# DLRM embedding lookup, pairwise feature interaction and top perceptron

A Trainium2 kernel in raw Bass, and a series of changes to it. Each change is traced through the code, then its result is given.

The kernel works through the batch in groups of 256 samples, each split into two tiles of 128. GPSIMD gathers the rows of 17 large tables by indirect DMA, while nine small tables are held in SBUF as a high and a low part and looked up by one-hot matmuls. The Tensor engine transposes gathered rows for `ET`, forms gram matrices in the two `psG` banks and runs the three perceptron layers, and the Scalar and Vector engines empty PSUM and prepare operands. Every engine but GPSIMD walks the same step list from `steps_of`, and `place_fills` assigns the fills of five `psB` banks in that order. All order between engines comes from counted semaphores.

## The inputs

The reference program's inputs, by name, type and shape:

~~~text
r_dense_output: float32 [2048, 128]
ids: int32 [2048, 26]
tbl_0: float32 [12500, 128]
tbl_1: float32 [1250, 128]
tbl_2: float32 [12500, 128]
tbl_3: float32 [1000, 128]
tbl_4: float32 [125000, 128]
tbl_5: float32 [12500, 128]
tbl_6: float32 [1250, 128]
tbl_7: float32 [1250, 128]
tbl_8: float32 [1250, 128]
tbl_9: float32 [1000, 128]
tbl_10: float32 [12500, 128]
tbl_11: float32 [1250, 128]
tbl_12: float32 [1000, 128]
tbl_13: float32 [1250, 128]
tbl_14: float32 [1000, 128]
tbl_15: float32 [1250, 128]
tbl_16: float32 [12500, 128]
tbl_17: float32 [12500, 128]
tbl_18: float32 [1000, 128]
tbl_19: float32 [1250, 128]
tbl_20: float32 [1000, 128]
tbl_21: float32 [1250, 128]
tbl_22: float32 [1000, 128]
tbl_23: float32 [1250, 128]
tbl_24: float32 [1000, 128]
tbl_25: float32 [1250, 128]
W_top1: float32 [607, 512]
b_top1: float32 [512]
W_top2: float32 [512, 256]
b_top2: float32 [256]
W_top3: float32 [256, 1]
~~~

## The kernel

This version passes the check below.

~~~python
import concourse.bass as bass
from concourse import mybir
from contextlib import ExitStack
P = 128
D = 128
GROUP = 4
DUO = 2 * P
HOT_TABLES = ((1000, 8), (1250, 1))
ROWS_P = 125
def dlrm_program(nc, dense_pairs, dense_rows, gather_idx, hot_idx, gathered, small, W1_dense, W1_pairs,
                 b1, W2, b2, w3, out):
    f32, f32r, i32 = mybir.dt.float32, mybir.dt.float32r, mybir.dt.int32
    ALU = mybir.AluOpType
    ACT = mybir.ActivationFunctionType
    batch = out.shape[0]
    DUOS = batch // DUO
    NG, NS = len(gathered), len(small)
    F = 1 + NG + NS
    PAIR = 2
    M = PAIR * (F - 1)
    LANE = P // 2
    MT = LANE + M
    H1, H2 = W1_dense.shape[-1], W2.shape[-1]
    M1, M2 = H1 // P, H2 // P
    PARTS = M1 + M2 + 1
    TILES = 2 * DUOS
    T_GROUPS = TILES * NG // 4
    SLOTS = 5
    G_SIZE = 8
    G_FILLS = DUO // GROUP // G_SIZE
    TILE_J = P // GROUP
    DUO_J = DUO // GROUP
    TILE_FILLS = TILE_J // G_SIZE
    ET_RING = 3
    RING = 4
    ID_RING = 3
    SPREAD_P = ROWS_P // 16 * 16
    BANKS = 5
    TABLE_K = [table.shape[0] // ROWS_P for table in small]
    TABLE_BASE = [sum(TABLE_K[:t]) for t in range(NS)]
    K_KINDS = sorted(set(TABLE_K))
    ROW_BASE = {k: sum(x for x in K_KINDS if x < k) for k in K_KINDS}
    CHUNK_K = 4
    CHUNK_LIST = []
    for t, k in enumerate(TABLE_K):
        pieces = -(-k // CHUNK_K)
        ends = [k * (i + 1) // pieces for i in range(pieces)]
        CHUNK_LIST += [(t, start, end - start) for start, end in zip([0] + ends, ends)]
    CHUNKS = len(CHUNK_LIST)
    HOT_FILLS = -(-NS // 2)
    HEAD_IDS = {1: 1, 3: 2, 5: 3, 7: 4}
    FILL_FIRST = [min(c for c in range(CHUNKS) if CHUNK_LIST[c][0] // 2 == i) for i in range(HOT_FILLS)]
    FILL_LAST = [max(c for c in range(CHUNKS) if CHUNK_LIST[c][0] // 2 == i) for i in range(HOT_FILLS)]
    FIRST = -(-2 * NG // 4) * 4
    KP = 3
    PAIRS = KP * P
    COLUMNS = [range(c, min(c + 4, F)) for c in range(1, F, 4)]
    BLOCKS = [range(1, 3), range(3, 5)] + COLUMNS[1:]
    block_base, rows_so_far = {}, 0
    for block in BLOCKS:
        block_base[block] = rows_so_far
        rows_so_far += len(block) * block[-1]
    assert rows_so_far == PAIRS
    def columns(d):
        return [("C", d, b) for b in range(len(COLUMNS))]
    def splits(d):
        return [("split", d, kp) for kp in range(KP)]
    def parts(d):
        return [("part", d, p) for p in range(PARTS)]
    HALVES = range(2 * DUOS + 1)
    WEIGHT = {"gram": 3, "hot": 2, "C": 1, "split": 1, "part": 4}
    def spread(steps, among):
        total, passed, placed, mixed = sum(WEIGHT[x[0]] for x in among), 0, 0, []
        for x in among:
            mixed.append(x)
            passed += WEIGHT[x[0]]
            while placed < len(steps) and (placed + 1) * total <= passed * (len(steps) + 1):
                mixed.append(steps[placed])
                placed += 1
        return mixed + steps[placed:]
    def turns_of(h):
        return [("T", n) for n in range(T_GROUPS) if 4 * n // NG == h]
    def steps_of(h):
        d, late = divmod(h, 2)
        grams = [("gram", (h - 1) // 2, (h - 1) % 2 * TILE_FILLS + i) for i in range(TILE_FILLS)] if h else []
        if h == TILES:
            rest = parts(DUOS - 2)[M1:]
            return (rest[:1] + grams[:2] + rest[1:2] + grams[2:] + rest[2:] + columns(DUOS - 1) +
                    splits(DUOS - 1) + parts(DUOS - 1))
        turns = turns_of(h)
        hots = [("hot", d + late, c) for c in range(CHUNKS)] if d + late < DUOS else []
        if h == 0:
            return hots[:5] + spread(turns, hots[5:])
        hots = hots[:CHUNKS // 2] if late else hots[CHUNKS // 2:]
        steps = []
        for i in range(TILE_FILLS):
            steps += grams[i:i + 1] + hots[i:i + 1]
        left = hots[TILE_FILLS:]
        if late:
            after = spread(left, parts(d - 1)[:M1]) if d else left
        elif d:
            turned = columns(d - 1) + splits(d - 1)
            after = spread(left, (parts(d - 2)[M1:] if d >= 2 else []) + turned)
        else:
            after = left
        return spread(turns, steps + after)
    STEPS = [step for h in HALVES for step in steps_of(h)]
    def hot_fill(d, c):
        return ("hot", d, FILL_FIRST[CHUNK_LIST[c][0] // 2])
    def place_fills():
        ends = {hot_fill(*step[1:]) if step[0] == "hot" else step: i for i, step in enumerate(STEPS)}
        ended, used, filled, places = [-1] * BANKS, [0] * BANKS, [0] * BANKS, {}
        for i, step in enumerate(STEPS):
            if step[0] == "gram" or (step[0] == "hot" and step[2] not in FILL_FIRST):
                continue
            bank = min(range(BANKS), key=lambda x: ended[x])
            assert ended[bank] < i
            filled[bank] += step[0] != "hot"
            places[step] = (bank, used[bank], filled[bank])
            used[bank] += 1
            ended[bank] = ends[step]
        return places
    PLACE = place_fills()
    def feature_and_tile(n, i):
        return (4 * n + i) % NG, (4 * n + i) // NG
    def gram_number(d, i):
        return d * G_FILLS + i
    def chunk_number(d, c):
        return d * CHUNKS + c
    ctx = ExitStack()
    with ctx:
        def sb(name, shape, dt):
            return ctx.enter_context(nc.sbuf_tensor(name, shape, dt))
        def pb(name, shape, dt):
            return ctx.enter_context(nc.psum_tensor(name, shape, dt))
        def sem(name):
            return ctx.enter_context(nc.semaphore(name))
        def sems(name, n):
            return [sem(f"{name}{i}") for i in range(n)]
        E = sb("E", [P, SLOTS, 4, D], f32)
        ET = sb("ET", [P, ET_RING, TILE_J, 2, F, PAIR], f32)
        tab_hi = sb("tab_hi", [P, sum(TABLE_K), D], f32r)
        tab_lo = sb("tab_lo", [P, sum(TABLE_K), D], f32r)
        one_hot = sb("one_hot", [P, RING, CHUNK_K, DUO], f32r)
        gidx = sb("gidx", [P, TILES * NG], i32)
        oidx = sb("oidx", [P, ID_RING, 2, DUO], i32)
        row_int = sb("row_int", [P, sum(K_KINDS)], i32)
        ident = sb("ident", [P, P], f32)
        second = sb("second", [P, 1], f32)
        S = sb("S", [P, F - 1, 2, DUO_J], f32)
        ZH = sb("ZH", [P, KP * H1 + 2 * H1], f32)
        U = ZH[:, M1 * DUO:M1 * DUO + GROUP * PAIRS].rearrange("p (v r) -> p v r", v=GROUP)
        h1 = ZH[:, 0:M1 * DUO].rearrange("p (m n) -> p m n", m=M1)
        Zp = sb("Zp", [P, 2, KP, DUO], f32r)
        Zp_hi, Zp_lo = Zp[:, 0], Zp[:, 1]
        w1p_hi, w1p_lo = sb("w1p_hi", [P, KP, H1], f32r), sb("w1p_lo", [P, KP, H1], f32r)
        Zd = sb("Zd", [P, DUO], f32)
        dense = sb("dense", [P, 2, DUO], f32)
        w1d_hi, w1d_lo = sb("w1d_hi", [P, H1], f32r), sb("w1d_lo", [P, H1], f32r)
        Zd_hi, Zd_lo = sb("Zd_hi", [P, DUO], f32r), sb("Zd_lo", [P, DUO], f32r)
        h2 = sb("h2", [P, M2, DUO], f32)
        w2 = sb("w2", [P, M1, H2], f32)
        w3s = sb("w3s", [P, M2], f32)
        b1s, b2s = sb("b1s", [P, M1], f32), sb("b2s", [P, M2], f32)
        Y = sb("Y", [1, DUO], f32)
        psB = [pb(f"psB{i}", [P, 512], f32) for i in range(BANKS)]
        psR = pb("psR", [P, 512], f32)
        psG = [pb(f"psG{i}", [P, 512], f32) for i in range(2)]
        raw_ET = ET[:, ET_RING - 1].rearrange("p j h f s -> p (j h f s)")
        raw_S, raw_w2 = S[:, :, :, :].rearrange("p f a j -> p (f a j)"), w2[:, :, :].rearrange("p k n -> p (k n)")
        raw_places = [(raw_ET, 0), (raw_ET, 1), (raw_ET, 2), (ZH, 0), (ZH, 1),
                      (raw_S, 0), (raw_S, 1), (raw_w2, 0), (raw_S[:, 2 * TABLE_K[0] * D:], 0)]
        def raw_table(h):
            tile, i = raw_places[h]
            return tile[0:ROWS_P, i * TABLE_K[h] * D:(i + 1) * TABLE_K[h] * D]
        def table_rows(tab, h):
            return tab[0:ROWS_P, TABLE_BASE[h]:TABLE_BASE[h] + TABLE_K[h]].rearrange("p k d -> p (k d)")
        raw_w1p = ZH[:, 0:KP * H1].rearrange("p (k n) -> p k n", k=KP)
        raw_w1d = ZH[:, KP * H1:].rearrange("p (a n) -> p a n", a=2)
        gidx_in = sems("gidx_in", 2)
        dense_in = sems("dense_in", 2)
        Zd_in = sem("Zd_in")
        oidx_in = sems("oidx_in", ID_RING)
        dense_out = sem("dense_out")
        table_in = sems("table_in", NS)
        w1d_in, w1p_in, weights_in = sem("w1d_in"), sem("w1p_in"), sem("weights_in")
        gathered_in = sems("gathered_in", SLOTS)
        Y_out = sem("Y_out")
        zeroed, ident_ready, row_id_ready = sem("zeroed"), sem("ident_ready"), sem("row_id_ready")
        row_int_ready, second_ready = sem("row_int_ready"), sem("second_ready")
        hi_ready, lo_ready = sem("hi_ready"), sem("lo_ready")
        w1d_ready, w1_hi_ready, w1_lo_ready = sem("w1d_ready"), sem("w1_hi_ready"), sem("w1_lo_ready")
        w1d_hi_ready, w1d_lo_ready = sem("w1d_hi_ready"), sem("w1d_lo_ready")
        Zd_hi_ready, Zd_lo_ready = sem("Zd_hi_ready"), sem("Zd_lo_ready")
        Zp_hi_ready = sem("Zp_hi_ready")
        bank_full, bank_out = sems("bank_full", BANKS), sems("bank_out", BANKS)
        G_full, G_first, G_out = sems("G_full", 2), sems("G_first", 2), sems("G_out", 2)
        G_cleared = sem("G_cleared")
        hot_full, hot_used = sems("hot_full", RING), sems("hot_used", RING)
        def wait_count(eng, sem_, count):
            if count > 0:
                eng.wait_ge(sem_, count)
        def wait_full(eng, fill):
            bank, _, filled = PLACE[fill]
            eng.wait_ge(bank_full[bank], filled)
            return psB[bank], bank_out[bank]
        def wait_empty(eng, fill):
            bank, used, _ = PLACE[fill]
            wait_count(eng, bank_out[bank], used)
            return psB[bank], bank_full[bank]
        def wait_out(eng, fill):
            bank, used, _ = PLACE[fill]
            eng.wait_ge(bank_out[bank], used + 1)
        def load_oidx(queue, n):
            d, first = n // HOT_FILLS, n % HOT_FILLS * 2
            many = min(2, NS - first)
            queue.dma_start(oidx[:, n % ID_RING, 0:many].rearrange("p t n -> p (t n)"),
                            hot_idx[d, first * DUO:(first + many) * DUO].partition_broadcast(P)
                            ).then_inc(oidx_in[n % ID_RING], 16)
        def load_next_oidx(queue, n):
            if n >= ID_RING:
                d, fill = divmod(n - ID_RING, HOT_FILLS)
                m = chunk_number(d, FILL_LAST[fill])
                queue.wait_ge(hot_full[m % RING], m // RING + 1)
            load_oidx(queue, n)
        block = ctx.enter_context(nc.Block())
        @block.gpsimd
        def _(pool):
            for k in K_KINDS:
                nc.gpsimd.iota(row_int[:, ROW_BASE[k]:ROW_BASE[k] + k], pattern=[[1, k]], base=0,
                               channel_multiplier=k).then_inc(row_int_ready, 1)
            nc.gpsimd.memset(ident[:, :], 0.0).then_inc(zeroed, 1)
            pool.wait_ge(zeroed, 1)
            nc.gpsimd.affine_select(out=ident[:, :], in_=ident[:, :], compare_op=ALU.not_equal,
                                    fill=1.0, base=0, pattern=[[-1, P]],
                                    channel_multiplier=1).then_inc(ident_ready, 1)
            pool.wait_ge(ident_ready, 1)
            pool.wait_ge(gidx_in[0], 16)
            for n in range(T_GROUPS):
                if n == FIRST // 4:
                    pool.wait_ge(gidx_in[1], 16)
                if n >= SLOTS:
                    wait_full(pool, ("T", n - SLOTS))
                for i in range(4):
                    nc.gpsimd.indirect_dma_start(
                        E[:, n % SLOTS, i, :], None, gathered[feature_and_tile(n, i)[0]],
                        bass.IndirectOffsetOnAxis(ap=gidx[:, 4 * n + i:4 * n + i + 1], axis=0),
                    ).then_inc(gathered_in[n % SLOTS], 16)
        @block.sync
        def _(sp):
            def load_dense(d):
                sp.dma_start(dense[:, d % 2], dense_pairs[d]).then_inc(dense_in[d % 2], 16)
            def load_table(h):
                rows = small[h].rearrange("(p k) d -> p (k d)", k=TABLE_K[h])
                for part in (slice(0, SPREAD_P), slice(SPREAD_P, ROWS_P)):
                    sp.dma_start(raw_table(h)[part], rows[part]).then_inc(table_in[h], 16)
            def store_rows(d):
                wait_out(sp, ("part", d, PARTS - 1))
                sp.dma_start(out[d * DUO:(d + 1) * DUO].rearrange("(a n) o -> a (n o)", a=1),
                             Y[:, :]).then_inc(Y_out, 16)
            sp.dma_start(gidx[:, 0:FIRST], gather_idx[:, 0:FIRST]).then_inc(gidx_in[0], 16)
            load_oidx(sp, 0)
            for h in range(NS):
                load_table(h)
                if h == 2:
                    load_dense(0)
                if h in HEAD_IDS:
                    load_next_oidx(sp, HEAD_IDS[h])
            sp.dma_start(gidx[:, FIRST:], gather_idx[:, FIRST:]).then_inc(gidx_in[1], 16)
            load_dense(1)
            def load_weights():
                sp.wait_ge(lo_ready, NS)
                sp.dma_start(raw_w1d, W1_dense.rearrange("a p n -> p a n")).then_inc(w1d_in, 16)
                sp.dma_start(raw_w1p, W1_pairs.rearrange("(k p) n -> p k n", k=KP)).then_inc(w1p_in, 16)
                sp.dma_start(w2[:, :, :], W2.rearrange("(k p) n -> p k n", p=P)).then_inc(weights_in, 16)
                sp.dma_start(b1s[:, :], b1).then_inc(weights_in, 16)
                sp.dma_start(b2s[:, :], b2).then_inc(weights_in, 16)
                sp.dma_start(w3s[:, :], w3).then_inc(weights_in, 16)
                sp.dma_start(Zd[:, :], dense_rows[0]).then_inc(Zd_in, 16)
            for h in HALVES:
                for step in steps_of(h):
                    if step == ("hot", 0, FILL_LAST[HOT_FILLS + 1 - ID_RING]):
                        load_weights()
                    elif step[0] == "gram" and step[2] == G_FILLS - 1 and step[1] + 2 < DUOS:
                        sp.wait_ge(dense_out, step[1] + 1)
                        load_dense(step[1] + 2)
                    elif step[0] == "part" and step[2] == PARTS - 1:
                        store_rows(step[1])
            sp.wait_ge(Y_out, 16 * DUOS)
        @block.tensor
        def _(pe):
            def turn_gathered(n):
                pe.wait_ge(gathered_in[n % SLOTS], 64 * (n // SLOTS + 1))
                bank, full = wait_empty(pe, ("T", n))
                for i in range(4):
                    turned = nc.tensor.transpose(bank[:, i * P:(i + 1) * P],
                                                 E[:, n % SLOTS, i, :], ident[:, :])
                turned.then_inc(full, 1)
            def hot_chunk(d, c):
                m, bank = chunk_number(d, c), psB[PLACE[hot_fill(d, c)][0]]
                t, k0, many = CHUNK_LIST[c]
                if c in FILL_FIRST:
                    wait_empty(pe, hot_fill(d, c))
                if d == 0 and k0 == 0:
                    pe.wait_ge(hi_ready, t + 1)
                pe.wait_ge(hot_full[m % RING], m // RING + 1)
                for tab in (tab_hi, tab_lo):
                    if d == 0 and k0 == 0 and tab is tab_lo:
                        pe.wait_ge(lo_ready, t + 1)
                    for i in range(many):
                        product = nc.tensor.matmul(
                            bank[:, t % 2 * DUO:(t % 2 + 1) * DUO], tab[0:ROWS_P, TABLE_BASE[t] + k0 + i, :],
                            one_hot[0:ROWS_P, m % RING, i, :],
                            start=(k0 + i == 0 and tab is tab_hi),
                            stop=(k0 + i == TABLE_K[t] - 1 and tab is tab_lo))
                product.then_inc(hot_used[m % RING], 1)
            def wait_ET(tile):
                last = {}
                for fill in ([("T", n) for n in range(tile * NG // 4, ((tile + 1) * NG - 1) // 4 + 1)] +
                             [("hot", tile // 2, c) for c in FILL_FIRST]):
                    bank, used, _ = PLACE[fill]
                    last[bank] = max(last.get(bank, 0), used + 1)
                for bank, count in last.items():
                    pe.wait_ge(bank_out[bank], count)
                pe.wait_ge(dense_out, tile // 2 + 1)
            def gram_fill(d, i):
                g, tile = gram_number(d, i), 2 * d + i // TILE_FILLS
                if i % TILE_FILLS == 0:
                    wait_ET(tile)
                wait_count(pe, G_out[g % 2], g // 2)
                for a in range(G_SIZE):
                    j = i % TILE_FILLS * G_SIZE + a
                    for q in range(GROUP // PAIR):
                        two = ET[:, tile % ET_RING, j, q].rearrange("p f s -> p (f s)")
                        gram = nc.tensor.matmul(psG[g % 2][q * LANE:q * LANE + M, a * M:(a + 1) * M],
                                                two[:, 0:M], two[:, PAIR:], start=True, stop=True)
                gram.then_inc(G_full[g % 2], 1)
            def turn_columns(d, b):
                if b == 0:
                    for g in (gram_number(d, G_FILLS - 2), gram_number(d, G_FILLS - 1)):
                        pe.wait_ge(G_out[g % 2], g // 2 + 1)
                bank, full = wait_empty(pe, ("C", d, b))
                for i, c in enumerate(COLUMNS[b]):
                    turned = nc.tensor.transpose(bank[0:DUO_J, i * P:i * P + MT], S[0:MT, c - 1, d % 2, :],
                                                 ident[0:MT, 0:MT])
                turned.then_inc(full, 1)
            def turn_pairs(d, kp):
                if kp == 0:
                    last = {}
                    for b in range(len(COLUMNS)):
                        bank, used, _ = PLACE["C", d, b]
                        last[bank] = used + 1
                    for bank, count in last.items():
                        pe.wait_ge(bank_out[bank], count)
                bank, full = wait_empty(pe, ("split", d, kp))
                for v in range(GROUP):
                    turned = nc.tensor.transpose(bank[:, v * DUO_J:(v + 1) * DUO_J],
                                                 U[0:DUO_J, v, kp * P:(kp + 1) * P], ident[0:DUO_J, 0:DUO_J])
                turned.then_inc(full, 1)
            def perceptron_part(d, p):
                bank, full = wait_empty(pe, ("part", d, p))
                def written(other):
                    wait_out(pe, ("part", d, other))
                if p < M1:
                    cols = slice(p * P, (p + 1) * P)
                    if p == 0:
                        pe.wait_ge(Zd_lo_ready, d + 1)
                    for w, z in ((w1d_hi, Zd_hi), (w1d_hi, Zd_lo), (w1d_lo, Zd_hi)):
                        nc.tensor.matmul(bank[:, 0:DUO], w[:, cols], z[:, :],
                                         start=(w is w1d_hi and z is Zd_hi), stop=False)
                    for kp in range(KP):
                        if p == 0:
                            wait_out(pe, ("split", d, kp))
                        for w, z in ((w1p_hi, Zp_hi), (w1p_hi, Zp_lo), (w1p_lo, Zp_hi)):
                            layer = nc.tensor.matmul(bank[:, 0:DUO], w[:, kp, cols], z[:, kp, :],
                                                     start=False, stop=(kp == KP - 1 and w is w1p_lo))
                elif p < M1 + M2:
                    cols = slice((p - M1) * P, (p - M1 + 1) * P)
                    for q in range(M1):
                        if p == M1:
                            written(q)
                        layer = nc.tensor.matmul(bank[:, 0:DUO], w2[:, q, cols], h1[:, q, :],
                                                 start=(q == 0), stop=(q == M1 - 1))
                else:
                    for q in range(M2):
                        written(M1 + q)
                        layer = nc.tensor.matmul(bank[0:1, 0:DUO], w3s[:, q:q + 1], h2[:, q, :],
                                                 start=(q == 0), stop=(q == M2 - 1))
                layer.then_inc(full, 1)
            pe.wait_ge(ident_ready, 1)
            for h in HALVES:
                if h == 1:
                    pe.wait_ge(G_cleared, 2)
                if h == 3:
                    pe.wait_ge(weights_in, 16 * 4)
                    pe.wait_ge(w1d_lo_ready, 1)
                    pe.wait_ge(w1_lo_ready, 1)
                for step in steps_of(h):
                    if step[0] == "T":
                        turn_gathered(step[1])
                    elif step[0] == "hot":
                        hot_chunk(step[1], step[2])
                    elif step[0] == "gram":
                        gram_fill(step[1], step[2])
                    elif step[0] == "C":
                        turn_columns(*step[1:])
                    elif step[0] == "split":
                        turn_pairs(*step[1:])
                    elif step[0] == "part":
                        perceptron_part(*step[1:])
        def gram_samples(g, q):
            return psG[g % 2][0:MT, 0:G_SIZE * M].rearrange("p (a f s) -> p f a s", a=G_SIZE, s=PAIR)[:, :, :, q]
        def gram_rows(d, i):
            return S[0:MT, :, d % 2, i * G_SIZE:(i + 1) * G_SIZE]
        def on_scalar(b):
            return b % 2 == 0
        def empty_columns(eng, d, b):
            bank, emptied = wait_full(eng, ("C", d, b))
            for block in BLOCKS:
                if block[0] not in COLUMNS[b]:
                    continue
                n, high, base = len(block), block[-1], block_base[block]
                at = block[0] - COLUMNS[b][0]
                turned = bank[0:DUO_J, at * P:(at + n) * P].rearrange(
                    "p (c h f s) -> p h s f c", c=n, h=2, s=PAIR)[:, :, :, 0:high]
                rows = U[0:DUO_J, :, base:base + n * high].rearrange("p (h s) (f c) -> p h s f c", h=2, c=n)
                copied = nc.scalar.copy(rows, turned) if eng is nc.scalar else nc.vector.tensor_copy(rows, turned)
            copied.then_inc(emptied, 1)
        def pairs_as_rows(d, kp):
            return psB[PLACE["split", d, kp][0]][:, 0:DUO]
        def empty_part(eng, d, p):
            bank, emptied = wait_full(eng, ("part", d, p))
            if p == PARTS - 1:
                if d:
                    eng.wait_ge(Y_out, 16 * d)
                done = nc.scalar.copy(Y[:, :], bank[0:1, 0:DUO])
            else:
                bias = b1s[:, p:p + 1] if p < M1 else b2s[:, p - M1:p - M1 + 1]
                dst = h1[:, p, :] if p < M1 else h2[:, p - M1, :]
                if eng is nc.scalar:
                    done = nc.scalar.activation(dst, bank[:, 0:DUO], ACT.Relu, bias=bias)
                else:
                    done = nc.vector.tensor_scalar(dst, bank[:, 0:DUO], bias, 0.0, ALU.add, ALU.max)
            done.then_inc(emptied, 1)
        @block.scalar
        def _(act):
            def round_table(h):
                act.wait_ge(table_in[h], 32)
                nc.scalar.copy(table_rows(tab_hi, h), raw_table(h)).then_inc(hi_ready, 1)
            def round_W1():
                act.wait_ge(w1p_in, 16)
                nc.scalar.copy(w1p_hi[:, :, :], raw_w1p).then_inc(w1_hi_ready, 1)
                act.wait_ge(w1d_ready, 1)
                nc.scalar.copy(w1d_hi[:, :], raw_w1d[:, 0, :]).then_inc(w1d_hi_ready, 1)
            def features(tile, f, n):
                return ET[:, tile % ET_RING].rearrange("p j h f s -> p f j h s")[:, f:f + n]
            def empty_gathered(n):
                bank, emptied = wait_full(act, ("T", n))
                if 4 * n % (2 * NG) < 4:
                    place_dense(4 * n // (2 * NG))
                for tile in sorted({feature_and_tile(n, i)[1] for i in range(4)}):
                    places = [i for i in range(4) if feature_and_tile(n, i)[1] == tile]
                    i, many = places[0], len(places)
                    copied = nc.scalar.copy(
                        features(tile, 1 + feature_and_tile(n, i)[0], many),
                        bank[:, i * P:(i + many) * P].rearrange(
                            "p (f j h s) -> p f j h s", f=many, h=2, s=PAIR))
                copied.then_inc(emptied, 1)
            def place_dense(d):
                act.wait_ge(dense_in[d % 2], 16 * (d // 2 + 1))
                for half in range(2):
                    placed = nc.scalar.copy(ET[:, (2 * d + half) % ET_RING, :, :, 0],
                                            dense[:, d % 2, half * P:(half + 1) * P].rearrange(
                                                "p (j h s) -> p j h s", h=2, s=PAIR))
                placed.then_inc(dense_out, 1)
            def empty_hot(d, c):
                m, bank = chunk_number(d, c), PLACE[hot_fill(d, c)][0]
                act.wait_ge(hot_used[m % RING], m // RING + 1)
                first = CHUNK_LIST[c][0] // 2 * 2
                many = min(2, NS - first)
                for half in range(2):
                    copied = nc.scalar.copy(
                        features(2 * d + half, 1 + NG + first, many),
                        psB[bank][:, 0:many * DUO].rearrange(
                            "p (f t j h s) -> p t f j h s", f=many, t=2, h=2, s=PAIR)[:, half])
                copied.then_inc(bank_out[bank], 1)
            def empty_gram_first(d, i):
                g = gram_number(d, i)
                act.wait_ge(G_full[g % 2], g // 2 + 1)
                nc.scalar.copy(gram_rows(d, i), gram_samples(g, 0)).then_inc(G_first[g % 2], 1)
            def round_pairs(d, kp):
                wait_full(act, ("split", d, kp))
                if kp == 0 and d:
                    wait_full(act, ("part", d - 1, M1 - 1))
                if kp == 0:
                    act.wait_ge(Zd_in, 16 * (d + 1))
                    nc.scalar.copy(Zd_hi[:, :], Zd[:, :]).then_inc(Zd_hi_ready, 1)
                nc.scalar.copy(Zp_hi[:, kp, :], pairs_as_rows(d, kp)).then_inc(Zp_hi_ready, 1)
            def load_Zd(d):
                wait_full(act, ("part", d - 1, M1 - 1))
                act.dma_start(Zd[:, :], dense_rows[d]).then_inc(Zd_in, 16)
            for h in range(2):
                round_table(h)
            rounded_tables = 2
            for h in HALVES:
                if h == 1:
                    act.wait_ge(lo_ready, NS)
                if h == 2:
                    round_W1()
                    act.wait_ge(w1d_lo_ready, 1)
                    act.wait_ge(w1_lo_ready, 1)
                if h == 3:
                    act.wait_ge(weights_in, 16 * 4)
                    act.wait_ge(w1_lo_ready, 1)
                for step in steps_of(h):
                    if step[0] == "T":
                        empty_gathered(step[1])
                    elif step[0] == "hot":
                        if step[1] == 0 and step[2] % 2 == 0 and rounded_tables < NS:
                            round_table(rounded_tables)
                            rounded_tables += 1
                        if step[2] in FILL_LAST:
                            empty_hot(step[1], step[2])
                            n = step[1] * HOT_FILLS + FILL_LAST.index(step[2]) + ID_RING
                            if max(HEAD_IDS.values()) < n < DUOS * HOT_FILLS:
                                load_next_oidx(act, n)
                    elif step[0] == "gram":
                        empty_gram_first(step[1], step[2])
                    elif step[0] == "C" and on_scalar(step[2]):
                        empty_columns(nc.scalar, *step[1:])
                    elif step[0] == "split":
                        round_pairs(*step[1:])
                    elif step[0] == "part" and step[2] % 2 == 0:
                        empty_part(nc.scalar, *step[1:])
                        if step[2] == M1 and step[1] + 1 < DUOS:
                            load_Zd(step[1] + 1)
        @block.vector
        def _(dve):
            def build_one_hot(m):
                d, c = m // CHUNKS, m % CHUNKS
                t, k0, many = CHUNK_LIST[c]
                n = d * HOT_FILLS + t // 2
                if c in FILL_FIRST:
                    dve.wait_ge(oidx_in[n % ID_RING], 16 * (n // ID_RING + 1))
                wait_count(dve, hot_used[m % RING], m // RING)
                row = ROW_BASE[TABLE_K[t]] + k0
                ids = oidx[0:ROWS_P, n % ID_RING, t % 2, :].unsqueeze(1).to_broadcast([ROWS_P, many, DUO])
                rows = psR[0:ROWS_P, row:row + many].unsqueeze(2).to_broadcast([ROWS_P, many, DUO])
                nc.vector.tensor_tensor(one_hot[0:ROWS_P, m % RING, 0:many], ids, rows,
                                        ALU.is_equal).then_inc(hot_full[m % RING], 1)
            def split_table(h):
                dve.wait_ge(hi_ready, h + 1)
                nc.vector.tensor_tensor(table_rows(tab_lo, h), raw_table(h), table_rows(tab_hi, h).bitcast(f32),
                                        ALU.subtract).then_inc(lo_ready, 1)
            def split_W1():
                dve.wait_ge(w1d_in, 16)
                nc.vector.tensor_tensor(raw_w1d[:, 0, :], raw_w1d[:, 0, :], raw_w1d[:, 1, :],
                                        ALU.add).then_inc(w1d_ready, 1)
                dve.wait_ge(w1_hi_ready, 1)
                nc.vector.tensor_tensor(w1p_lo[:, :, :], raw_w1p, w1p_hi[:, :, :].bitcast(f32),
                                        ALU.subtract).then_inc(w1_lo_ready, 1)
                dve.wait_ge(w1d_hi_ready, 1)
                nc.vector.tensor_tensor(w1d_lo[:, :], raw_w1d[:, 0, :], w1d_hi[:, :].bitcast(f32),
                                        ALU.subtract).then_inc(w1d_lo_ready, 1)
            def empty_gram(d, i):
                g = gram_number(d, i)
                dve.wait_ge(G_first[g % 2], g // 2 + 1)
                mine = second[0:MT, :].bitcast(i32).unsqueeze(2).to_broadcast([MT, F - 1, G_SIZE])
                nc.vector.copy_predicated(gram_rows(d, i), mine, gram_samples(g, 1)).then_inc(G_out[g % 2], 1)
            def split_pairs(d, kp):
                if kp == 0:
                    dve.wait_ge(Zd_hi_ready, d + 1)
                    nc.vector.tensor_tensor(Zd_lo[:, :], Zd[:, :], Zd_hi[:, :].bitcast(f32),
                                            ALU.subtract).then_inc(Zd_lo_ready, 1)
                dve.wait_ge(Zp_hi_ready, KP * d + kp + 1)
                split = nc.vector.tensor_tensor(Zp_lo[:, kp, :], pairs_as_rows(d, kp),
                                                Zp_hi[:, kp, :].bitcast(f32), ALU.subtract)
                split.then_inc(bank_out[PLACE["split", d, kp][0]], 1)
            for psum in psG:
                nc.vector.memset(psum[:, :], 0.0).then_inc(G_cleared, 1)
            dve.wait_ge(ident_ready, 1)
            nc.vector.tensor_reduce(second[:, :], ident[:, :].rearrange("p (x s) -> p x s", s=PAIR)[:, :, 1],
                                    mybir.AxisListType.X, ALU.add).then_inc(second_ready, 1)
            dve.wait_ge(second_ready, 1)
            dve.wait_ge(row_int_ready, len(K_KINDS))
            nc.vector.tensor_copy(psR[:, 0:sum(K_KINDS)], row_int[:, :]).then_inc(row_id_ready, 1)
            dve.wait_ge(row_id_ready, 1)
            for m in range(RING):
                build_one_hot(m)
                if m % 2:
                    split_table(m // 2)
            built_tables = 2
            for h in HALVES:
                if h == 2:
                    split_W1()
                for step in steps_of(h):
                    if step[0] == "hot":
                        m = chunk_number(step[1], step[2]) + RING
                        if m < DUOS * CHUNKS:
                            build_one_hot(m)
                        if step[1] == 0 and step[2] % 2 == 0 and built_tables < NS:
                            split_table(built_tables)
                            built_tables += 1
                    elif step[0] == "gram":
                        empty_gram(step[1], step[2])
                    elif step[0] == "C" and not on_scalar(step[2]):
                        empty_columns(nc.vector, *step[1:])
                    elif step[0] == "split":
                        split_pairs(*step[1:])
                    elif step[0] == "part" and step[2] % 2 == 1:
                        empty_part(nc.vector, *step[1:])
_TABLES = 26
def kernel(**inputs):
    import numpy as _np
    import concourse.bacc as _bacc
    from concourse import mybir as _mybir
    from concourse.bass_utils import run_bass_kernel_spmd as _run
    x = {name: _np.asarray(a) for name, a in inputs.items()}
    batch = x["ids"].shape[0]
    small = [t for rows, many in HOT_TABLES
             for t in [t for t in range(_TABLES) if x[f"tbl_{t}"].shape[0] == rows][:many]]
    gathered = [t for t in range(_TABLES) if t not in small]
    duos = batch // DUO
    ids = x["ids"].reshape(duos, GROUP, 2, 32, _TABLES).transpose(0, 2, 3, 1, 4)
    ids = ids.reshape(duos, 2, P, _TABLES)
    gather_idx = ids[:, :, :, gathered].transpose(2, 0, 1, 3).reshape(P, duos * len(gathered) * 2)
    hot_idx = ids[:, :, :, small].reshape(duos, DUO, len(small)).transpose(0, 2, 1)
    dense = x["r_dense_output"].reshape(duos, DUO, D)
    dense_rows = dense.transpose(0, 2, 1)
    dense_pairs = dense.reshape(duos, GROUP, DUO // GROUP, D).transpose(0, 3, 2, 1).reshape(duos, D, DUO)
    order = [0] + [1 + t for t in gathered + small]
    F = len(order)
    first = _np.cumsum([0] + [F - 1 - a for a in range(F)])
    W1 = x["W_top1"]
    blocks = [(1, 3), (3, 5)] + [(c, min(c + 4, F)) for c in range(5, F, 4)]
    rows = []
    for low, high in blocks:
        for f in range(high - 1):
            for c in range(low, high):
                a, b = sorted((order[f], order[c]))
                rows.append(W1[128 + int(first[a]) + b - a - 1] if f < c else _np.zeros_like(W1[0]))
    arrays = {
        "dense_pairs": dense_pairs,
        "dense_rows": dense_rows,
        "gather_idx": gather_idx,
        "hot_idx": hot_idx.reshape(duos, len(small) * DUO),
        "W1_dense": _np.stack([W1[:128], W1[-128:]]),
        "W1_pairs": _np.stack(rows),
        "b1": x["b_top1"].reshape(-1, 128).T,
        "W2": x["W_top2"],
        "b2": x["b_top2"].reshape(-1, 128).T,
        "w3": x["W_top3"].reshape(-1, 128).T,
    }
    for t in range(_TABLES):
        arrays[f"tbl_{t}"] = x[f"tbl_{t}"]
    arrays = {name: _np.ascontiguousarray(a) for name, a in arrays.items()}
    nc = _bacc.Bacc("TRN2", target_bir_lowering=False, num_devices=1)
    aps = {name: nc.dram_tensor(name, a.shape, _mybir.dt.from_np(a.dtype), kind="ExternalInput").ap()
           for name, a in arrays.items()}
    out = nc.dram_tensor("out", (batch, 1), _mybir.dt.float32, kind="ExternalOutput").ap()
    dlrm_program(nc, aps["dense_pairs"], aps["dense_rows"], aps["gather_idx"], aps["hot_idx"],
                 [aps[f"tbl_{t}"] for t in gathered], [aps[f"tbl_{t}"] for t in small],
                 aps["W1_dense"], aps["W1_pairs"], aps["b1"], aps["W2"], aps["b2"], aps["w3"], out)
    result = _run(nc, [arrays], core_ids=[0])
    return result.results[0]["out"]
~~~

## The check

Each version is built for the chip and then run in the instruction-level simulator with its race detector on. The run must end, and the outputs must be finite and agree with the reference within bounds. A version can fail by a data race (a PSUM bank conflict among them), a semaphore race, a deadlock, NaN or inf, wrong values, a read of memory that it has not written, or a refusal by the build. The simulator fills memory that was never written with NaN and refuses most reads of bytes that still belong to an earlier tile.

## Change 1, to the kernel above

~~~diff
--- before.py
+++ after.py
@@ -173,6 +173,10 @@
         def raw_table(h):
             tile, i = raw_places[h]
             return tile[0:ROWS_P, i * TABLE_K[h] * D:(i + 1) * TABLE_K[h] * D]
+        def raw_pieces(h):
+            cols = TABLE_K[h] * D
+            pieces = [(psG[i][0:ROWS_P, :], slice(i * 512, (i + 1) * 512)) for i in range(2)]
+            return pieces + [(raw_table(h)[:, 1024:], slice(1024, cols))] if cols > 1024 else pieces
         def table_rows(tab, h):
             return tab[0:ROWS_P, TABLE_BASE[h]:TABLE_BASE[h] + TABLE_K[h]].rearrange("p k d -> p (k d)")
         raw_w1p = ZH[:, 0:KP * H1].rearrange("p (k n) -> p k n", k=KP)
@@ -188,7 +192,7 @@
         Y_out = sem("Y_out")
         zeroed, ident_ready, row_id_ready = sem("zeroed"), sem("ident_ready"), sem("row_id_ready")
         row_int_ready, second_ready = sem("row_int_ready"), sem("second_ready")
-        hi_ready, lo_ready = sem("hi_ready"), sem("lo_ready")
+        hi_ready, raw_ready, lo_ready = sem("hi_ready"), sem("raw_ready"), sem("lo_ready")
         w1d_ready, w1_hi_ready, w1_lo_ready = sem("w1d_ready"), sem("w1_hi_ready"), sem("w1_lo_ready")
         w1d_hi_ready, w1d_lo_ready = sem("w1d_hi_ready"), sem("w1d_lo_ready")
         Zd_hi_ready, Zd_lo_ready = sem("Zd_hi_ready"), sem("Zd_lo_ready")
@@ -447,6 +451,10 @@
             def round_table(h):
                 act.wait_ge(table_in[h], 32)
                 nc.scalar.copy(table_rows(tab_hi, h), raw_table(h)).then_inc(hi_ready, 1)
+                wait_count(act, lo_ready, h)
+                for place, cols in raw_pieces(h)[0:2]:
+                    copied = nc.scalar.copy(place, raw_table(h)[:, cols])
+                copied.then_inc(raw_ready, 1)
             def round_W1():
                 act.wait_ge(w1p_in, 16)
                 nc.scalar.copy(w1p_hi[:, :, :], raw_w1p).then_inc(w1_hi_ready, 1)
@@ -550,8 +558,15 @@
                                         ALU.is_equal).then_inc(hot_full[m % RING], 1)
             def split_table(h):
                 dve.wait_ge(hi_ready, h + 1)
-                nc.vector.tensor_tensor(table_rows(tab_lo, h), raw_table(h), table_rows(tab_hi, h).bitcast(f32),
-                                        ALU.subtract).then_inc(lo_ready, 1)
+                dve.wait_ge(raw_ready, h + 1)
+                for place, cols in raw_pieces(h):
+                    split = nc.vector.tensor_tensor(table_rows(tab_lo, h)[:, cols], place,
+                                                    table_rows(tab_hi, h)[:, cols].bitcast(f32), ALU.subtract)
+                split.then_inc(lo_ready, 1)
+            def clear_G():
+                dve.wait_ge(lo_ready, NS)
+                for psum in psG:
+                    nc.vector.memset(psum[:, :], 0.0).then_inc(G_cleared, 1)
             def split_W1():
                 dve.wait_ge(w1d_in, 16)
                 nc.vector.tensor_tensor(raw_w1d[:, 0, :], raw_w1d[:, 0, :], raw_w1d[:, 1, :],
@@ -576,8 +591,6 @@
                 split = nc.vector.tensor_tensor(Zp_lo[:, kp, :], pairs_as_rows(d, kp),
                                                 Zp_hi[:, kp, :].bitcast(f32), ALU.subtract)
                 split.then_inc(bank_out[PLACE["split", d, kp][0]], 1)
-            for psum in psG:
-                nc.vector.memset(psum[:, :], 0.0).then_inc(G_cleared, 1)
             dve.wait_ge(ident_ready, 1)
             nc.vector.tensor_reduce(second[:, :], ident[:, :].rearrange("p (x s) -> p x s", s=PAIR)[:, :, 1],
                                     mybir.AxisListType.X, ALU.add).then_inc(second_ready, 1)
@@ -601,6 +614,8 @@
                         if step[1] == 0 and step[2] % 2 == 0 and built_tables < NS:
                             split_table(built_tables)
                             built_tables += 1
+                            if built_tables == NS:
+                                clear_G()
                     elif step[0] == "gram":
                         empty_gram(step[1], step[2])
                     elif step[0] == "C" and not on_scalar(step[2]):
~~~

`round_table` now also copies the first 1024 raw columns into the two `psG` banks, `split_table` subtracts from those copies, and the zeroing of `psG` moves into `clear_G` after the last table. Two things are to be checked: whether the new `lo_ready` and `raw_ready` waits can always be met in engine order, and whether both `psG` banks are zeroed after their last staging read and before the first gram.

There are nine small tables, so `NS` is 9. `wait_count(act, lo_ready, h)` holds the staging of table h until `split_table(h - 1)` has raised `lo_ready` to h; for h = 0 it emits nothing. `split_table(h)` needs `hi_ready` and `raw_ready` at h + 1, both from `round_table(h)`. Both engines treat tables 0 and 1 at their heads and table h from 2 on at hot step c = 2(h - 2). Before its split the Vector engine runs `build_one_hot(c + 4)`, which needs chunk c of table c // 2, already split. The `psB` banks used up to chunk c had their earlier fills end at earlier steps. Each wait points backwards, so all are met.

`clear_G` runs when `built_tables` is 9, at hot step 12, and waits for `lo_ready` 9. The Trainium skill (PSUM page) calls the VectorE queue strict FIFO, so that count covers every staging read, and each split had waited for its copies. The two memsets bring `G_cleared` to 2, awaited at `h == 1`; half 0 holds no gram.

Verdict: it passes the check.

Result: the version passed the check.

## Change 2, on top of change 1

~~~diff
--- before.py
+++ after.py
@@ -591,6 +591,8 @@
                 split = nc.vector.tensor_tensor(Zp_lo[:, kp, :], pairs_as_rows(d, kp),
                                                 Zp_hi[:, kp, :].bitcast(f32), ALU.subtract)
                 split.then_inc(bank_out[PLACE["split", d, kp][0]], 1)
+            for psum in psG:
+                nc.vector.memset(psum[:, :], 0.0).then_inc(G_cleared, 1)
             dve.wait_ge(ident_ready, 1)
             nc.vector.tensor_reduce(second[:, :], ident[:, :].rearrange("p (x s) -> p x s", s=PAIR)[:, :, 1],
                                     mybir.AxisListType.X, ALU.add).then_inc(second_ready, 1)
~~~

The Vector engine again clears both `psG` banks at the head of its stream, each memset incrementing `G_cleared`, while `clear_G` keeps its own two memsets and increments. Two things are to be checked: whether the copies of `round_table` into `psG` are ordered after the leading memsets, and whether `G_cleared` reaching 2 tells the Tensor engine that the memsets of `clear_G` have finished.

The loop `for psum in psG:` puts two memsets at the front of the Vector queue, each over 128 partitions of one bank. The Scalar engine starts with `round_table(0)`. It waits for `table_in[0]` at 32, raised by the two DMAs of `load_table(0)`, which the Sync engine issues without waiting for the Vector engine. Its other wait, `wait_count(act, lo_ready, h)`, emits nothing when h is 0. The copy into `psG[0][0:ROWS_P, :]` and the leading memset of that bank therefore have no order.

The leading memsets alone bring `G_cleared` to 2, so that count no longer speaks for `clear_G`. Order still holds there: the Vector engine builds chunk 17 at hot step 13, after `clear_G` at step 12, and the Tensor engine awaits that chunk's `hot_full` in half 0.

The first pair decides. By the Trainium skill's PSUM page, two engines in one bank and quadrant collide without arbitration, and a colliding Scalar or Vector write is mostly dropped. This is a data race on `psG[0]`.

Verdict: it fails with a data race.

Result: the version failed with a data race.

~~~text
PsumBankConflict: PSUM bank conflict (core 0): Activation WRITE(psG0) and the earlier DVE WRITE(psG0) both use PSUM bank 6, partitions 0-31, and nothing orders them: the earlier instruction is DVE instruction #1 and engine Activation is only synchronized with DVE instructions through #0. Two engines may not access one 2048-byte PSUM bank within the same 32-partition quadrant at the same time, reads included and whether or not their bytes overlap (here partitions 0-127 on DVE and 0-124 on Activation): the bank is one single-ported RAM per partition and the hardware does not arbitrate. On trn2 the NEFF runs to completion and NRT reports TRAINIUM_NC_ERROR_TYPE_PSUM_COLLISION (NRT_EXEC_COMPLETED_WITH_ERR, code 1004), a colliding read can return corrupted data and a colliding Activation or DVE write is mostly dropped; measured for every pairing of a PE write, an Activation read or write and a DVE read or write in one block, clean across quadrants and across banks. Order the two with a semaphore wait, or put them on different banks. (neuron-cc's scheduler fences such pairs, in a pass concourse does not run; Tile serializes the accesses to each PSUM bank.)
[cut]
~~~

## Change 3, on top of change 1

~~~diff
--- before.py
+++ after.py
@@ -452,7 +452,7 @@
                 act.wait_ge(table_in[h], 32)
                 nc.scalar.copy(table_rows(tab_hi, h), raw_table(h)).then_inc(hi_ready, 1)
                 wait_count(act, lo_ready, h)
-                for place, cols in raw_pieces(h)[0:2]:
+                for place, cols in raw_pieces(h):
                     copied = nc.scalar.copy(place, raw_table(h)[:, cols])
                 copied.then_inc(raw_ready, 1)
             def round_W1():
~~~

`round_table` now copies every piece that `raw_pieces` returns, so for the table wider than 1024 columns it also copies `raw_table(h)[:, 1024:]` onto itself. Two things are to be checked: whether that copy leaves the raw values unchanged with source and destination the same bytes, and whether the increment of `raw_ready` on the last copy orders all the pieces before the reads in `split_table`.

The ninth table has `TABLE_K` 10, so `cols` is 1280 and the third piece is 256 fp32 columns of `raw_S`, columns 3072 to 3327. The copy stores the values it reads, so the numbers stay. `raw_ready` is raised once per table, on the last copy. The Trainium skill (PSUM page) gives ScalarE a strict FIFO queue, so that increment covers the earlier pieces, and `split_table(8)` waits for 9.

Another reader of those bytes decides. The line `nc.scalar.copy(table_rows(tab_hi, h), raw_table(h))` reads all 1280 columns, and the new copy writes the last 256 of them. The reader's only increment is `hi_ready`, on which the Scalar engine never waits. The one wait between them, `lo_ready` at 8, is met by `split_table(7)`, which had waited for `hi_ready` and `raw_ready` at 8. It vouches for `round_table(7)` and nothing later.

The write thus follows a possibly unfinished read by queue position alone, which the race detector refuses. The numbers are not what fails here, since the bytes are rewritten with their own values.

Verdict: it fails with a data race.

Result: the version failed with a data race.

~~~text
RaceCondition: Single-core race (core 0)
WRITE(S) without proper synchronization with prior op READ(S) which is Activation instruction #37, but this WRITE is only synchronized with Activation instructions through #32.
Prior Instruction I-5086 : ACT TensorCopy wait:S[table_in8]>=32 out=[dt.float32r@tab_hi_set+8192:[[9472, 125], [1, 1280]]] in=[dt.float32@S_set+2048:[[3328, 125], [1, 1280]]]  update:S[hi_ready]++1
Current Instruction I-5090 : ACT TensorCopy out=[dt.float32@S_set+3072:[[3328, 125], [1, 256]]] in=[dt.float32@S_set+3072:[[3328, 125], [1, 256]]]  update:S[raw_ready]++1
~~~

## Change 4, on top of change 1

~~~diff
--- before.py
+++ after.py
@@ -175,8 +175,10 @@
             return tile[0:ROWS_P, i * TABLE_K[h] * D:(i + 1) * TABLE_K[h] * D]
         def raw_pieces(h):
             cols = TABLE_K[h] * D
-            pieces = [(psG[i][0:ROWS_P, :], slice(i * 512, (i + 1) * 512)) for i in range(2)]
-            return pieces + [(raw_table(h)[:, 1024:], slice(1024, cols))] if cols > 1024 else pieces
+            pieces = [(psG[0][0:ROWS_P, :], slice(0, 512)), (psG[1][0:ROWS_P, :], slice(512, 1024))]
+            if cols > 1024:
+                pieces.append((psR[0:ROWS_P, DUO:DUO + cols - 1024], slice(1024, cols)))
+            return pieces
         def table_rows(tab, h):
             return tab[0:ROWS_P, TABLE_BASE[h]:TABLE_BASE[h] + TABLE_K[h]].rearrange("p k d -> p (k d)")
         raw_w1p = ZH[:, 0:KP * H1].rearrange("p (k n) -> p k n", k=KP)
~~~

For the table wider than 1024 columns, `raw_pieces` now names columns of `psR` from `DUO` on as the third piece, in place of the raw rows in SBUF. Two things are to be checked: whether those columns stay clear of the row ids that `build_one_hot` reads from `psR`, and whether `round_table` writes every piece that `split_table` reads before it increments `raw_ready`.

The row ids lie in `psR[:, 0:sum(K_KINDS)]`, which is columns 0 to 17, since `K_KINDS` is 8 and 10. `build_one_hot` reads only from there. The new piece is `psR[0:ROWS_P, DUO:DUO + cols - 1024]`; for the ninth table `cols` is 1280, so it covers columns 256 to 511 of the same bank. The two ranges are disjoint, and the row ids stay intact.

`round_table` loops over `raw_pieces(h)[0:2]`, so for every table it stages only the two `psG` pieces and raises `raw_ready` on the second. `split_table` loops over all of `raw_pieces(h)`. For h = 8 its waits for `hi_ready` and `raw_ready` at 9 are met, and it subtracts from `psG[0]`, then `psG[1]`, then `psR` columns 256 to 511.

The only instruction in the kernel that writes `psR` is the `tensor_copy` of `row_int` into columns 0 to 17. The third subtract therefore takes 256 columns that nothing ever wrote, as the raw values behind rows 8 and 9 of each partition in `tab_lo`. The kernel reads unwritten PSUM.

Verdict: it reads memory that it has not written, or goes out of bounds.

Result: the version read memory that it had not written, or went out of bounds.

~~~text
RuntimeError: Attempt to read data for psum tensor psR (id: 6) accessed memory that's uninitialized
~~~
